# A change to a kernel

A Trainium2 kernel in raw Bass. Each change is traced through the code before it is run; then its result is given, and at the end why.

## The inputs

From the reference program:

~~~python
kernel_name = 'mk_xattn_ffn_d2_seqx_r4_8ab025'
~~~

The reference program's inputs, by name, type and shape:

~~~text
x: float32 [32, 112, 256]
ctx_1024: float32 [32, 375, 256]
L0_xattn_Wq: float32 [256, 1024]
L0_xattn_Wk: float32 [256, 1024]
L0_xattn_Wv: float32 [256, 1024]
L0_xattn_Wo: float32 [1024, 256]
L0_xattn_bo: float32 [256]
L0_ffn_w1: float32 [1024, 256]
L0_ffn_conv_w: float32 [1024, 1, 3]
L0_ffn_conv_b: float32 [1024]
L0_ffn_w2: float32 [256, 1024]
L1_xattn_Wq: float32 [256, 256]
L1_xattn_Wk: float32 [256, 256]
L1_xattn_Wv: float32 [256, 256]
L1_xattn_Wo: float32 [256, 256]
L1_xattn_q_norm_w: float32 [16]
L1_xattn_k_norm_w: float32 [16]
L1_ffn_w1: float32 [1024, 256]
L1_ffn_b1: float32 [1024]
L1_ffn_w2: float32 [256, 1024]
L1_ffn_b2: float32 [256]
~~~

## The kernel

This version passes the check below. Parts that the changes do not touch are left out, as marked.

~~~python
from contextlib import ExitStack
import numpy as np
import concourse.bass as bass
from concourse import mybir
F32 = mybir.dt.float32
F32R = mybir.dt.float32r
BF16 = mybir.dt.bfloat16
ALU = mybir.AluOpType
ACT = mybir.ActivationFunctionType
AX_X = mybir.AxisListType.X
P = 128
ROUND = 12582912.0
# ... lines 13 to 19 left out
class Steps:
# ... lines 21 to 30 left out
    def link(self, eng, ins):
        self.n += 1
        ins.then_inc(self.sem, 1)
        done = self.n if self.round is None else self.round * self.per + (self.base + self.n)
        eng.wait_ge(self.sem, done)
def xattn_ffn_kernel(nc, A, x3_dram, out):
    B, T, D = A["x"].shape
    S = A["ctx"].shape[2]
    INNER = A["wq0"].shape[1]
    F = A["f0w1T"].shape[1]
    H = 16
    DH0 = INNER // H
    DH1 = D // H
    DC = D // P
    IC = INNER // P
    FC = F // P
    KT = 3
    SK = S // KT
    SE = S + S % 2
    HT = 4
    SPLIT = 3
    assert SK * KT == S and SK <= P and IC == 8 and FC == 8 and DC == 2 and HT * T <= 512
# ... lines 53 to 56 left out
    assert B * D <= IC * SE + KT * INNER + 3 * KT * D and NCH * DC * CW <= 4 * DC * INNER
    G = H
    PAIRS = H // 2
    HEADS1 = [8 * c + n for c in range(DC) for n in (0, 4, 2, 6, 1, 5, 3, 7)]
    with ExitStack() as ctx:
        def sb(name, shape, dt=F32):
            return ctx.enter_context(nc.sbuf_tensor(name, shape, dt))
        def sem(name):
            return ctx.enter_context(nc.semaphore(name))
        ps = ctx.enter_context(nc.psum_tensor("ps", [P, 4, 512], F32))
        pt = ctx.enter_context(nc.psum_tensor("pt", [P, 2, 512], F32))
        pa = ctx.enter_context(nc.psum_tensor("pa", [P, 2, 512], F32))
        pt_b0, pt_b1 = (pt[:, n, :].bitcast(BF16) for n in range(2))
        pa_b0 = pa[:, 0, :].bitcast(BF16)
# ... lines 71 to 74 left out
        nhalf = sb("nhalf", [P, KT * H])
# ... lines 76 to 79 left out
        ropk = sb("ropk", [SK, KT, 2, DH1])
        nwq = sb("nwq", [T, 2, DH1])
        nwk = sb("nwk", [SK, 2, DH1])
# ... lines 83 to 120 left out
        k0_size, v0_size, k1_size = IC * SE, KT * INNER, KT * D
        room = sb("room", [P, k0_size + v0_size + 3 * k1_size])
        kT0 = room[:, 0:k0_size].rearrange("p (c s) -> p c s", c=IC)
        v0 = room[:, k0_size:k0_size + v0_size].rearrange("p (k n) -> p k n", k=KT)
        k1, k1a, k1b = (room[0:SK, k0_size + v0_size + n * k1_size:k0_size + v0_size + (n + 1) * k1_size]
                        .rearrange("p (k d) -> p k d", k=KT) for n in range(3))
# ... lines 127 to 139 left out
        probT = sb("probT", [SK, 8, KT, T])
# ... lines 141 to 146 left out
        oT = sb("oT", [P, IC, T], F32R)
        oT1 = sb("oT1", [P, DC, T])
# ... lines 149 to 169 left out
        krs = sb("krs", [SK, 3, KT * H])
# ... lines 171 to 174 left out
        v1 = sb("v1", [SK, KT, H // 2, 4, DH1])
# ... lines 176 to 184 left out
        outc = flat(probT)[0:T, 0:CH * D].rearrange("p (c d) -> p c d", c=CH)
# ... lines 186 to 188 left out
        hrel = [stage[n % 2][:, n // 2 * 2 * CW:(n // 2 + 1) * 2 * CW].rearrange("p (c n) -> p c n", c=2)
                for n in range(4)]
        hq3 = [flat(room, BF16)[:, n:n + HT * CW].rearrange("p (f n) -> p f n", f=HT)
               for room, n in ((q_room, 0), (q_room, HT * CW), (hp, 0), (hq3_room, 0))]
        hidden_a = [ps[:, 0:2, 0:CW], ps[:, 2:4, 0:CW], pt[:, 0:2, 0:CW]]
        hidden_b = hidden_a[0:2]
        mxh = flat(th)[:, 0:NCH * FC].rearrange("p (c f) -> p c f", f=FC)
        row2 = flat(th)[0:T, NCH * FC:NCH * FC + 2 * D].rearrange("p (n d) -> p n d", n=2)
        dg2 = flat(z)[:, 2 * B:2 * B + 2 * D].rearrange("p (n d) -> p n d", n=2)
        stage_half, hi_half, lo_half = ([v[:, :, n * INNER // 2:(n + 1) * INNER // 2] for n in range(2)]
                                        for v in (stage[0].rearrange("p (c n) -> p c n", c=DC), wk0[0], wk0[1]))
        names = (
# ... lines 201 to 207 stand in the diff
            "k1_sq k1_var k1_rope k1T_ready k1T_sb wo1_ready x3_ready x3_out dve_steps pool_steps "
            "dve_end wT_ready wT_sb rstd3 g_ready g_used x3_in x3_last scales3 xn3_ready xq3_ready xq3T_ready xq3T_sb hA_ready "
            "hA_max row_ready row_sb hB_ready hB_relu hB_q o3_ready o3_scaled x3b_ready o3_sum o3_low o3_high"
        ).split()
        s = {n: sem(n) for n in names}
        block = ctx.enter_context(nc.Block())
        AHEAD = 2
        ROWS = ((0, 64), (64, T))
        LEAD = 4
        def v0_bank(i):
            return (ps[0:SK, 1, :], ps[0:SK, 2, :], ps[0:SK, 3, :], ps[0:SK, 3, :], pt[0:SK, 1, :], pa[0:SK, 0, :])[i]
        OPENING, MIDDLE, CLOSING = range(3)
        def pair_of(i, part):
            if part == OPENING:
                return 0, i
            if part == CLOSING:
                return 1, i
            if i < LEAD:
                return 0, i
# ... lines 227 to 232 stand in the diff
        def _(sp):
            def load_w(dst, src, name):
                sp.dma_start(dst, src).then_inc(s[name], 16)
            def load_ctx(k):
                sp.dma_start(craw[:], A["ctx"][k].rearrange("(c p) s -> p c s", p=P)).then_inc(s["ctx_in"], 16)
            def load_x(k):
                sp.dma_start(xin[:], A["x"][k]).then_inc(s["x_in"], 16)
            wk0_half = [A["wk0"].rearrange("(c p) n -> p c n", p=P)[:, :, n * INNER // 2:(n + 1) * INNER // 2] for n in range(2)]
            load_w(stage_half[0], wk0_half[0], "wk0_in")
            load_ctx(0)
            load_w(stage_half[1], wk0_half[1], "wk0b_in")
            load_w(ident[:], A["ident"], "ident_ready")
# ... lines 245 to 263 left out
            def next_inputs(k):
# ... lines 265 to 267 left out
                sp.wait_ge(s["xbo_ready"], k)
# ... lines 269 to 281 left out
            def load_rows(first, end, name):
                sp.dma_start(x3_all[:, first:end, :], x3_rows[:, first:end, :]).then_inc(s[name], 16)
            sp.wait_ge(s["x3_out"], 16 * (B - 1) + 16)
            sp.wait_ge(s["pv"], at(0, CLOSING, B - 1))
# ... lines 286 to 300 left out
        def _(pe):
            TERMS = [(l, r, c) for l, r in ((1, 0), (0, 1), (0, 0)) for c in range(DC)]
            def exact3(dst, left, right, first=0, end=len(TERMS)):
                for n, (l, r, c) in list(enumerate(TERMS))[first:end]:
# ... lines 305 to 313 left out
            def k0_terms(j, first=0, end=len(TERMS)):
                return exact3(ps[:, (j + 1) % 4, 0:SE], lambda l, c: wk0[l][:, c, j * P:(j + 1) * P],
                              lambda r, c: cT[r][:, c, :], first, end)
            def v0_proj(k, pieces):
                for i in pieces:
                    if i < 3:
                        pe.wait_ge(s["k0_sb"], k * IC + (i + 5))
                    elif i == 3:
                        pe.wait_ge(s["v0_sb"], k * 6 + 3)
                    v0_terms(i).then_inc(s["v0_ready"], 1)
            def v0_terms(i, first=0, end=len(TERMS)):
                t, half = i // 2, i % 2
                return exact3(v0_bank(i), lambda l, c: cT[l][:, c, t * SK:(t + 1) * SK],
                              lambda r, c: wv0[r][:, c, half * 512:(half + 1) * 512], first, end)
# ... lines 328 to 333 left out
            def q0_proj(k, g, heads=range(HT)):
# ... lines 335 to 340 left out
                if HT - 1 in heads:
                    last.then_inc(s["q0_ready"], 1)
            def scores(i, part, b):
                layer, p = pair_of(i, part)
                if part != OPENING or i >= 2:
                    pe.wait_ge(s["exped"], at(i - 1, part, b))
                j = p - (IC - SPLIT)
                if layer == 0 and part == MIDDLE and j >= 0:
                    pe.wait_ge(s["k0_lo"], b * (SPLIT + 1) + (SPLIT + 1))
# ... lines 350 to 354 left out
                    last.then_inc(s["scores"], 1)
                    return
                if layer == 1 and p >= HT:
# ... lines 358 to 361 left out
                            last = pe.matmul(ps[0:T, 2 * (i % 2) + n, 0:SE], q[rows, h % 4, :], k1_split[rows, e, :],
                                             start=(e == 1), stop=(e == 0 and q is q1_hi))
                    last.then_inc(s["scores"], 1)
                    return
                for n in range(2):
                    if layer == 0:
                        r = DH0 * n
                        q, k = q0[r:r + DH0, p, :], kT0[r:r + DH0, p, 0:S]
                    else:
                        h = HEADS1[2 * p + n]
                        r = 64 * (h % 8 // 4)
                        q, k = q1[r:r + 64, h % 4, :], kT1[r:r + 64, 0, 0:S]
# ... lines 374 to 379 stand in the diff
                    pe.wait_ge(s["normed"], 2 * at(i, part, b) + 2)
                    pe.matmul(pt[:, 0, 511:512], identb[0:64, :], identb[0:64, 0:1], start=True, stop=True)
                    for n in range(2):
# ... lines 383 to 399 stand in the diff
                p = pair_of(i, part)[1]
                pe.wait_ge(s["pT_even"], at(i + 1, part, b))
                pe.wait_ge(s["pT_odd"], at(i + 1, part, b))
                for t in range(KT):
                    for n in range(2):
                        r = DH0 * n
                        h = 2 * p + n
                        last = pe.matmul(pa[r:r + DH0, p // HT, (p % HT) * T:(p % HT + 1) * T],
                                         v0[0:SK, t, h * DH0:(h + 1) * DH0], probT[:, 2 * (i % 4) + n, t, :],
                                         start=(t == 0), stop=(t == KT - 1))
                last.then_inc(s["pv"], 1)
            def values1(i, part, b):
                p = pair_of(i, part)[1]
                pe.wait_ge(s["pT_even"], at(i + 2, part, b))
                pe.wait_ge(s["pT_odd"], at(i + 2, part, b))
                for t in range(KT):
                    for n in range(4):
                        pair, odd = HEADS1[2 * p + n] // 2, HEADS1[2 * p + n] % 2
                        r = 32 * (pair % 4)
                        vals = v1[:, t, pair, 2 * odd:2 * odd + 2, :].rearrange("p a e -> p (a e)")
                        last = pe.matmul(pa[r:r + 32, 1, (pair // 4) * T:(pair // 4 + 1) * T], vals,
                                         probT[:, (2 * (i % 4) + n) % 8, t, :],
                                         start=(odd == 0 and t == 0), stop=(odd == 1 and t == KT - 1))
                last.then_inc(s["pv"], 2)
            def kv1_proj(b, t):
# ... lines 425 to 436 stand in the diff
                    if half == 1 and o is oT_lo:
                        pe.wait_ge(s["o_lo"], b * 2 + 2)
                    for j in range(HT * half, HT * half + HT):
                        last = pe.matmul(pa[0:T, 0, 0:D], o[:, j, :], w[:, j, :], start=(j == 0 and w is wo0_lo),
                                         stop=(j == IC - 1 and o is oT_lo))
                if half == 1:
                    last.then_inc(s["wo_ready"], 1)
            def query_turn(b, c):
                pe.wait_ge(s["q1_norm"], b * DC + (c + 1))
                pe.transpose(pa[:, 1, c * T:(c + 1) * T], q1b[:, c * P:(c + 1) * P], ident[0:T, 0:T])\
                    .then_inc(s["q1T_ready"], 1)
            def attention(part, b):
                count = G if part == MIDDLE else PAIRS
                for i in range(count):
                    if part == MIDDLE and pair_of(i + AHEAD, part) == (1, 0):
                        pe.wait_ge(s["q1_sb"], b + 1)
                    if part != OPENING and pair_of(i + AHEAD, part) == (1, HT):
                        pe.wait_ge(s["k1_lo"], b * 2 + 2)
                    if i + AHEAD < count:
                        scores(i + AHEAD, part, b)
                    if part == MIDDLE and i == 0:
                        pe.wait_ge(s["q1_rope"], b + 1)
                        pe.wait_ge(s["q1_sq"], b + 1)
                        v0_proj(b + 1, [5])
                        query_turn(b, 0)
                    if part == MIDDLE and i == 1:
                        pe.wait_ge(s["v0_sb"], b * 6 + 11)
                    if i >= 1:
                        turn(i - 1, part, b)
                    if part == MIDDLE and i == 3:
                        query_turn(b, 1)
# ... lines 468 to 474 stand in the diff
                        pe.wait_ge(s["v0_sb"], 6)
                    if i >= 3 and i % 2 == 1 and pair_of(i - 3, part)[0] == 0:
                        values0(i - 3, part, b)
                        values0(i - 2, part, b)
                    if i >= 3 and pair_of(i - 3, part) in ((1, 0), (1, 2), (1, 4), (1, 6)):
                        values1(i - 3, part, b)
                    if part != CLOSING and i >= count - 2:
                        k = 0 if part == OPENING else b + 1
                        if i == count - 2:
                            pe.wait_ge(s["exped"], at(count - 1, part, b))
                            if part == OPENING:
                                pe.wait_ge(s["w_lo"], 4)
                                pe.wait_ge(s["late_in"], 64)
                        kv1_proj(k, i - (count - 2))
                if part != CLOSING:
                    pe.wait_ge(s["exped"], at(count, part, b))
                    kv1_proj(k, 2)
                if part == MIDDLE:
                    wo1_product(b)
                turn(count - 1, part, b)
                if part == CLOSING:
                    values1(PAIRS - 2, part, b)
                    wo1_product(b)
                else:
                    values0(count - 2, part, b)
                    if part == OPENING:
                        pe.wait_ge(s["wo0_lo"], 1)
                    wo0_product(k, 0)
            def rest(b, last_batch):
                values0(G - 1, MIDDLE, b - 1)
                if not last_batch:
                    pe.wait_ge(s["kv1_sb"], b * KT + KT)
# ... lines 507 to 523 left out
                pe.matmul(pa[:, 1, 0:T], ones[0:T, :], diag[:], start=True, stop=True).then_inc(s["rb_ready"], 1)
# ... lines 525 to 527 left out
                for j in range(FC):
                    for c in range(DC):
                        last = pe.matmul(pt[:, j // HT, (j % HT) * T:(j % HT + 1) * T], f0w1[:, c, j * P:(j + 1) * P],
# ... lines 531 to 540 left out
                for j in range(FC):
                    if j % HT == 0:
                        pe.wait_ge(s["y_ready"], b * 2 + (j // HT + 1))
                    last = pe.transpose(pa[0:T, j // HT, (j % HT) * P:(j % HT + 1) * P], th[:, j, :], ident[:])
# ... lines 545 to 561 left out
                for c in range(DC):
                    for t in range(KT):
                        last = pe.transpose(pa[:, c, t * SK:(t + 1) * SK], k1b[:, t, c * P:(c + 1) * P],
                                            ident[0:SK, 0:SK])
                    last.then_inc(s["k1T_ready"], 1)
                for j in range(FC):
                    if j % HT == 0:
                        pe.wait_ge(s["hqT_sb"], b * 2 + (j // HT + 1))
                    last = pe.matmul(pt[0:T, 0, 0:D], hqT[:, j, :], f0w2[:, j, :], start=(j == 0), stop=(j == FC - 1))
                last.then_inc(s["ffn_ready"], 1)
                if not last_batch:
                    pe.wait_ge(s["q0_sb"], b * 2 + 3)
                    scores(0, MIDDLE, b)
# ... lines 575 to 578 left out
                for c in range(DC):
                    last = pe.transpose(pt[:, 0, c * T:(c + 1) * T], xn[:, c * P:(c + 1) * P], ident[0:T, 0:T])
# ... lines 581 to 585 left out
                for c in range(DC):
                    last = pe.matmul(pa[0:T, 0, 0:D], xn2T[:, c, :], wq1[:, c, :], start=(c == 0), stop=(c == DC - 1))
                last.then_inc(s["q1_ready"], 1)
                if not last_batch:
                    v0_terms(4, 0, 2)
                    pe.wait_ge(s["v0_sb"], b * 6 + 10)
                    pe.wait_ge(s["q0_sb"], b * 2 + 4)
                    scores(1, MIDDLE, b)
                    v0_terms(4, 2).then_inc(s["v0_ready"], 1)
                else:
# ... lines 596 to 601 left out
                    for i in range(AHEAD):
                        scores(i, CLOSING, b)
            def idle_products(count, bank):
                for _ in range(count):
                    pe.matmul(bank, wv0[0][:, 0, 0:P], cT[0][:, 0, :], start=True, stop=True)
            def weight_sum(n):
                pe.wait_ge(s["wsum_ready"], n + 1)
                pe.matmul(pa[:, 1, n:n + 1], ones[:], wmean[:, n:n + 1], start=True, stop=True)\
# ... lines 610 to 627 left out
            pe.wait_ge(s["q0_sb"], 2)
            pe.wait_ge(s["v0_sb"], 5)
            for i in range(AHEAD):
                scores(i, OPENING, 0)
            idle_products(12, pt[:, 0, 0:SE])
            attention(OPENING, 0)
            pe.wait_ge(s["w_quant"], 2)
            with pe.Fori(0, B - 1) as b:
                rest(b, False)
                attention(MIDDLE, b)
            rest(B - 1, True)
            attention(CLOSING, B - 1)
# ... lines 640 to 650 left out
            pe.transpose(pt[0:1, 0, 0:T], t8[0:T, 0, 0:1], ident[0:T, 0:T]).then_inc(s["g_ready"], 1)
            pe.wait_ge(s["g_used"], 2)
            pe.matmul(pt[:, 1, 0:1], ones[0:1, :], t8[0:1, 1, 0:1], start=True, stop=True).then_inc(s["g_ready"], 1)
# ... lines 654 to 680 left out
            idle_products(14, pa[:, 1, 0:SE])
            pe.wait_ge(s["g_used"], 3)
            pe.transpose(pt[0:1, 0, 0:P], t8[:, 2, 0:1], ident[:]).then_inc(s["g_ready"], 1)
            pe.wait_ge(s["g_used"], 4)
            pe.matmul(pt[:, 1, 0:1], ones[0:1, :], t8[0:1, 3, 0:1], start=True, stop=True).then_inc(s["g_ready"], 1)
# ... lines 686 to 690 left out
            def second(c, n):
# ... lines 692 to 695 left out
                dst = (pt if n < 2 else pa)[0:T, n % 2, 0:D]
# ... lines 697 to 705 left out
            for n in range(2):
                last = pe.matmul(pa[0:T, n, 0:D], ones[:, 0:T], dg2[:, n, :], start=True, stop=True)
            last.then_inc(s["row_ready"], 1)
            pe.wait_ge(s["row_sb"], 2)
            for c in range(NCH):
                for n in range(4):
                    if n < 3 and c + 1 < NCH:
                        hidden_again(c + 1, n + 1)
                    elif n == 3 and c + 2 < NCH:
# ... lines 715 to 717 left out
        def _(act):
            def copy(dst, src):
                return act.activation(dst, src, ACT.Copy)
            def ctx_hi(k):
                act.wait_ge(s["ctx_in"], k * 16 + 16)
                copy(cT[0][:, :, 0:S], craw[:]).then_inc(s["cT_hi"], 1)
            def k0_copy(k, pieces):
                for j in pieces:
                    act.wait_ge(s["k0_ready"], k * IC + (j + 1))
                    copy(kT0[:, j, :], ps[:, (j + 1) % 4, 0:SE]).then_inc(s["k0_sb"], 1)
            def x0_copy(k):
                act.wait_ge(s["xT0_ready"], k + 1)
                copy(xn0T[:], ps[:, 0, 0:DC * T].rearrange("p (c t) -> p c t", c=DC)).then_inc(s["xT0_sb"], 1)
            def v0_copy(k, pieces):
                for i in pieces:
                    act.wait_ge(s["v0_ready"], k * 6 + (i + 1))
                    copy(v0[0:SK, i // 2, (i % 2) * 512:(i % 2 + 1) * 512], v0_bank(i))\
                        .then_inc(s["v0_sb"], 1)
            def turned(i, part, b):
                if by_rows(i, part):
                    act.wait_ge(s["pT"], 2 * at(i, part, b) + 2)
                    copy(probT[:, 2 * (i % 4):2 * (i % 4) + 2, :, 0:64],
                         pt[0:SK, 0, 0:2 * KT * 64].rearrange("p (n k t) -> p n k t", n=2, k=KT))\
# ... lines 741 to 747 stand in the diff
                act.wait_ge(s["maxed"], at(i + 1, part, b))
                if part != OPENING or i >= 4:
                    act.wait_ge(s["pT"], 2 * at(i - 3, part, b))
                for n in range(2):
                    g = layer * H + 2 * p + n
                    ins = act.activation(prob(i, n), ps[0:T, 2 * (i % 2) + n, 0:S], ACT.Exp, bias=nmx[:, g:g + 1],
                                         accum_out=rsum[:, g:g + 1])
                ins.then_inc(s["exped"], 1)
            def weight_shift(n):
                act.wait_ge(s["w_clip"], n + 1)
                act.activation(flat((f0w1, f0w2)[n], BF16), stage[1 - n], ACT.Identity, bias=whole[:, 1:2])\
                    .then_inc(s["w_quant"], 1)
            def kv1_copy(b, t):
                act.wait_ge(s["kv1_ready"], b * KT + (t + 1))
                copy(k1[:, t, :], ps[0:SK, t, 0:D])
                act.activation(k1a[:, t, :], ps[0:SK, t, 0:D], ACT.Square)
                copy(v1[:, t, :, 0:4:3, :], ps[0:SK, t, D:2 * D].rearrange("p (j o e) -> p j o e", o=2, e=DH1))\
                    .then_inc(s["kv1_sb"], 1)
            def attention(part, b):
                count = G if part == MIDDLE else PAIRS
                k = 0 if part == OPENING else b + 1
                for i in range(count):
                    if part == OPENING and i in (1, 5):
                        weight_shift(i // 5)
                    if part == OPENING and i == 3:
                        weight_round(1)
                    if part == OPENING and i == 6:
                        act.wait_ge(s["wo0_in"], 16)
# ... lines 776 to 785 stand in the diff
                        exps(i + AHEAD, part, b)
                        if part == MIDDLE and i == 0:
                            v0_copy(b + 1, [5])
                        if part == MIDDLE and i == 3:
# ... lines 790 to 795 stand in the diff
                if part != CLOSING:
                    kv1_copy(k, 2)
                else:
                    o1_copy(part, b)
            def query_upper(b):
                act.wait_ge(s["q0_sb"], b * 2 + 4)
                copy(q0_hi[:], q0[:, IC - SPLIT:IC, :]).then_inc(s["k0_hi"], 1)
            def key_upper(b, j):
                act.wait_ge(s["k0_sb"], b * IC + 2 * IC)
                copy(k0_split[j][:, 0, :], kT0[:, IC - SPLIT + j, :]).then_inc(s["k0_hi"], 1)
            def key1_upper(b):
                act.wait_ge(s["k1T_sb"], b * DC + DC)
                copy(k1_split[:, 0, :], kT1[:, 1, :]).then_inc(s["k1_hi"], 1)
            def query_copies(b):
                act.wait_ge(s["q1T_ready"], b * DC + DC)
# ... lines 811 to 819 stand in the diff
                act.wait_ge(s["pv"], at(G, MIDDLE, b - 1))
                copy(oT[:, HT:IC, :], pa[:, 1, 0:HT * T].rearrange("p (j t) -> p j t", j=HT)).then_inc(s["o_sb"], 1)
                if not last_batch:
                    k0_copy(b + 1, range(0, 4))
                act.wait_ge(s["xqT_ready"], b + 1)
                copy(xqT[:], pt_b0[:, 0:DC * T].rearrange("p (c t) -> p c t", c=DC)).then_inc(s["xqT_sb"], 1)
                act.wait_ge(s["rb_ready"], b + 1)
                copy(rb[:], pa[:, 1, 0:T]).then_inc(s["rb_sb"], 1)
                if not last_batch:
                    k0_copy(b + 1, [4])
                for j in range(FC):
                    if j % HT == 0:
# ... lines 832 to 846 left out
                act.activation(hr[:, F // 2:F], pa[0:T, 1, :], ACT.Copy, scale=am[:, 4:5]).then_inc(s["hr_ready"], 1)
# ... lines 848 to 851 left out
                for n, bank in enumerate((pt_b0, pt_b1)):
                    act.wait_ge(s["hqT_ready"], b * 2 + (n + 1))
                    copy(hqT[:, HT * n:HT * n + HT, :], bank[:, 0:HT * T].rearrange("p (c t) -> p c t", c=HT))\
                        .then_inc(s["hqT_sb"], 1)
                for c in range(DC):
                    act.wait_ge(s["k1T_ready"], b * DC + (c + 1))
                    copy(kT1[:, c, 0:S], pa[:, c, 0:S]).then_inc(s["k1T_sb"], 1)
# ... lines 859 to 863 left out
                copy(xn2T[:], pt[:, 0, 0:DC * T].rearrange("p (c t) -> p c t", c=DC)).then_inc(s["xn2T_sb"], 1)
                if not last_batch:
                    exps(0, MIDDLE, b)
                act.wait_ge(s["q1_read"], b + 1)
                act.activation(qsq, pa[0:T, 0, 0:D], ACT.Square, scale=st[:, 2, 2:3]).then_inc(s["q1_sq"], 1)
                if not last_batch:
                    exps(1, MIDDLE, b)
                    v0_copy(b + 1, [4])
                else:
                    query_copies(b)
                    for i in range(AHEAD):
                        exps(i, CLOSING, b)
# ... lines 876 to 880 left out
            copy(hi_half[0], stage_half[0]).then_inc(s["w_hi"], 1)
# ... lines 882 to 884 left out
            copy(hi_half[1], stage_half[1]).then_inc(s["w_hi"], 1)
            act.wait_ge(s["wv0_in"], 16)
            copy(flat(wv0[0], F32R), stage[1]).then_inc(s["w_hi"], 1)
            k0_copy(0, range(4))
            act.wait_ge(s["wkv1_in"], 16)
            copy(flat(wkv1[0], F32R), stage[0][:, 0:DC * 2 * D]).then_inc(s["w_hi"], 1)
# ... lines 891 to 896 left out
            for i in range(AHEAD):
                exps(i, OPENING, 0)
            attention(OPENING, 0)
            with act.Fori(0, B - 1) as b:
                rest(b, False)
                attention(MIDDLE, b)
            rest(B - 1, True)
            attention(CLOSING, B - 1)
            for n, w in enumerate((f1w1, f1w2)):
                for c in range(DC):
                    act.wait_ge(s["wT_ready"], 2 * n + c + 1)
                    src = ps[:, 2 * n + c, :].bitcast(BF16)
                    if n == 0:
                        copy(w[:, c, :], src).then_inc(s["wT_sb"], 1)
                    else:
                        copy(w[:, :, c * P:(c + 1) * P], src.rearrange("p (f d) -> p f d", f=FC))\
# ... lines 913 to 919 left out
            def xqT3_copy(c):
                act.wait_ge(s["xq3T_ready"], c + 1)
                copy(xqT3[:, bass.ds(c, 1), :, :].rearrange("p a d n -> p (a d) n"),
# ... lines 923 to 948 left out
            copy(row2[:], pa[0:T, 0:2, 0:D]).then_inc(s["row_sb"], 1)
# ... lines 950 to 953 left out
        def _(dve):
# ... lines 955 to 957 left out
            def q0_copy(k, g):
                dve.wait_ge(s["q0_ready"], k * 2 + (g + 1))
                dve.tensor_scalar(q0[:, HT * g:HT * g + HT, :],
                                  ps[:, g + 1, 0:HT * T].rearrange("p (j t) -> p j t", j=HT),
                                  DH0 ** -0.5, None, ALU.mult).then_inc(s["q0_sb"], 1)
            def carry_wait():
                dve.tensor_copy(am[:, 7:8], nhalf[0:T, 0:1])
            def moments(src, n, k):
                link(dve.bn_stats(st[:, n, 2:8], src))
                carry_wait()
                dve.bn_aggr(st[:, n, 0:2], st[:, n, 2:8]).then_inc(s[f"var{n}"], 1)
            def normalise(dst, src, n, k):
                dve.wait_ge(s[f"rstd{n}"], k + 1)
                return dve.tensor_scalar(dst, src, st[:, n, 0:1], st[:, n, 2:3], ALU.subtract, ALU.mult)
            def centre(dst, src, n, k):
                dve.wait_ge(s[f"var{n}"], k + 1)
                link(dve.tensor_scalar(dst, src, st[:, n, 0:1], None, ALU.subtract))
            def turned(i, part, b):
# ... lines 976 to 986 stand in the diff
                g = layer * H + 2 * p
                dve.wait_ge(s["scores"], at(i + 1, part, b))
                top = dve.tensor_reduce(nmx[:, g:g + 2], ps[0:T, 2 * (i % 2):2 * (i % 2) + 2, 0:S], AX_X, ALU.max,
                                        negate=True)
                top.then_inc(s["maxed"], 1)
            def row_sum(i, part, b):
                layer, p = pair_of(i, part)
                g = layer * H + 2 * p
                dve.wait_ge(s["exped"], at(i + 1, part, b))
                dve.reciprocal(rinv[:, g:g + 2], rsum[:, g:g + 2]).then_inc(s["recip"], 1)
            def query_masks(b):
                dve.wait_ge(s["q1T_ready"], b * DC + 1)
                dve.tensor_tensor(q1[:], pa[:, 1, 0:T].unsqueeze(1).to_broadcast([P, 4, T]),
                                  mask1[:].unsqueeze(2).to_broadcast([P, 4, T]), ALU.mult).then_inc(s["q1_sb"], 1)
            def key1_rest(b):
                dve.wait_ge(s["k1T_sb"], b * DC + DC)
                dve.wait_ge(s["k1_hi"], b + 1)
                dve.tensor_tensor(k1_split[:, 1, :], kT1[:, 1, :], k1_split[:, 0, :].bitcast(F32), ALU.subtract)\
                    .then_inc(s["k1_lo"], 1)
            def query1_rest(b):
                dve.wait_ge(s["q1T_ready"], b * DC + DC)
                dve.wait_ge(s["q1_sb_act"], b + 1)
                for m in range(4):
                    ins = dve.scalar_tensor_tensor(q1_lo[:, m, :], pa[:, 1, T:2 * T], mask1[:, m:m + 1],
                                                   q1_hi[:, m, :].bitcast(F32), ALU.mult, ALU.subtract)
                ins.then_inc(s["k1_lo"], 1)
# ... lines 1013 to 1017 left out
            def query_scale(b, c):
                dve.wait_ge(s["q1_rope"], b + 1)
                dve.wait_ge(s["q1_rstd"], b * DC + (c + 1))
                half = q1b[:, c * P:(c + 1) * P].rearrange("p (h e) -> p h e", e=DH1)
                dve.tensor_tensor(half, half, qrs[:, 2, 8 * c:8 * c + 8].unsqueeze(2).to_broadcast([T, 8, DH1]),
                                  ALU.mult).then_inc(s["q1_norm"], 1)
            def query_rest(b):
                dve.wait_ge(s["k0_hi"], b * (SPLIT + 1) + (SPLIT + 1))
                dve.wait_ge(s["q0_sb"], b * 2 + 4)
                dve.tensor_tensor(q0_lo[:], q0[:, IC - SPLIT:IC, :], q0_hi[:].bitcast(F32), ALU.subtract)\
                    .then_inc(s["k0_lo"], 1)
            def key_rest(b, j):
                dve.wait_ge(s["k0_hi"], b * (SPLIT + 1) + (j + 1))
# ... lines 1031 to 1037 stand in the diff
            def k1_squares(b, t):
                dve.wait_ge(s["kv1_sb"], b * KT + (t + 1))
                dve.tensor_reduce(krs[:, 0, t * H:(t + 1) * H], k1a[:, t, :].rearrange("p (h e) -> p h e", e=DH1),
                                  AX_X, ALU.add).then_inc(s["k1_sq"], 1)
            def quantise(dst, src, tmp, b):
                link(dve.tensor_reduce(am[:, 0:1], src, AX_X, ALU.max, apply_absolute_value=True))
                dve.wait_ge(s["rstd1"], b + 1)
                link(dve.tensor_scalar(am[:, 0:1], am[:, 0:1], st[:, 1, 2:3], A8_EPS, ALU.mult, ALU.max))
                link(dve.reciprocal(am[:, 1:2], am[:, 0:1]))
                link(dve.tensor_scalar(am[:, 1:2], am[:, 1:2], st[:, 1, 2:3], 127.0, ALU.mult, ALU.mult))
                link(dve.tensor_scalar(tmp, src, am[:, 1:2], ROUND, ALU.mult, ALU.add))
                return dve.tensor_scalar(dst, tmp, ROUND, 127.0, ALU.subtract, ALU.min)
            def ternary(n, part):
# ... lines 1051 to 1055 left out
                elif part == 1:
                    dve.wait_ge(s["wsum_done"], n + 1)
                    link(dve.tensor_scalar(wmean[:, m:m + 1], pa[:, 1, n:n + 1], 1.0 / (F * D), 1e-5, ALU.mult,
# ... lines 1059 to 1063 left out
            def x3_step(n, b):
# ... lines 1065 to 1068 left out
                elif n == 1:
                    dve.wait_ge(s["x3_ready"], b + 2)
                    dve.tensor_reduce(mx3[:, bass.ds(b, 1)], x3[:], AX_X, ALU.max)
                elif n == 2:
                    link(dve.bn_stats(st[:, 3, 2:8], x3[:]))
                elif n == 3:
# ... lines 1075 to 1078 left out
            def scales(n, part):
# ... lines 1080 to 1087 left out
                elif part == 1:
# ... lines 1089 to 1092 left out
            def attention(part, b, last_middle=False):
                count = G if part == MIDDLE else PAIRS
                k = 0 if part == OPENING else b + 1
                for i in range(count):
                    if part == OPENING and i == count - 1:
# ... lines 1098 to 1100 left out
                    if part == OPENING and i in (1, 2, 4):
                        ternary(1, (1, 2, 4).index(i))
                    if i + AHEAD < count:
                        row_max(i + AHEAD, part, b)
                    if part == MIDDLE and i == 0:
                        query_scale(b, 0)
                    if i + 1 < count:
                        row_sum(i + 1, part, b)
                    if part == MIDDLE and i == 0:
                        query_masks(b)
                    if i >= 1:
                        turned(i - 1, part, b)
                    if part == MIDDLE and i == 1:
                        query_scale(b, 1)
                    if part == CLOSING and i == 0:
# ... lines 1116 to 1127 stand in the diff
                    k1_squares(k, 1)
                turned(count - 1, part, b)
                if last_middle:
                    scales(0, 1)
                if part != CLOSING:
                    k1_squares(k, 2)
                    dve.wait_ge(s["k1_sq"], k * KT + KT)
                    dve.tensor_scalar(krs[:, 1, :], krs[:, 0, :], 1.0 / DH1, RMS_EPS, ALU.mult, ALU.add)\
                        .then_inc(s["k1_var"], 1)
                if part == MIDDLE:
                    for n in range(5):
                        x3_step(n, b)
            def rest(b, last_batch):
                values_lo(b, 1)
# ... lines 1142 to 1148 left out
                dve.wait_ge(s["wo_ready"], b + 1)
                dve.wait_ge(s["xbo_ready"], b + 1)
                dve.tensor_tensor(x1[:], pa[0:T, 0, 0:D], xbo[:], ALU.add).then_inc(s["x1_ready"], 1)
                dve.wait_ge(s["x1_ready"], b + 1)
# ... lines 1153 to 1161 left out
                dve.wait_ge(s["hp_zero"], b + 1)
                for n in range(2):
                    dve.wait_ge(s["h_ready"], b * 2 + (n + 1))
                    dve.tensor_tensor(hp[:, HT * n:HT * n + HT, 1:T + 1],
                                      pt[:, n, 0:HT * T].rearrange("p (j t) -> p j t", j=HT),
# ... lines 1167 to 1179 left out
                for n in range(2):
                    dve.wait_ge(s["tanh_ready"], b * 2 + (n + 1))
                    half = slice(HT * n * T, (HT * n + HT) * T)
                    dve.scalar_tensor_tensor(flat(th)[:, half], flat(th)[:, half], 1.0, flat(z)[:, half], ALU.add,
                                             ALU.mult).then_inc(s["y_ready"], 1)
                for n, m in ((0, 3), (1, 6)):
                    dve.wait_ge(s["yT_ready"], b * 2 + (n + 1))
                    ins = dve.tensor_reduce(am[:, m:m + 1], pa[0:T, n, :], AX_X, ALU.max, apply_absolute_value=True)
# ... lines 1188 to 1195 left out
                link(dve.tensor_scalar(hr[:, lo], pa[0:T, 0, :], am[:, 4:5], ROUND, ALU.mult, ALU.add))
# ... lines 1197 to 1207 left out
                dve.scalar_tensor_tensor(x2[:], pt[0:T, 0, 0:D], am[:, 5:6], x1[:], ALU.mult, ALU.add)\
# ... lines 1209 to 1213 left out
                if not last_batch:
                    row_max(0, MIDDLE, b)
# ... lines 1216 to 1220 left out
                if not last_batch:
                    row_sum(0, MIDDLE, b)
                dve.wait_ge(s["q1_ready"], b + 1)
                dve.wait_ge(s["rstd2"], b + 1)
                dve.scalar_tensor_tensor(q1b[:].rearrange("p (h e) -> p h e", h=H),
                                         pa[0:T, 0, 0:D].rearrange("p (h e) -> p h e", h=H), st[:, 2, 2:3],
                                         ropq[:, 0:1, :].to_broadcast([T, H, DH1]), ALU.mult, ALU.mult)
                q = pa[0:T, 0, 0:D].rearrange("p (h o e) -> p h o e", h=H, o=2)
# ... lines 1229 to 1235 left out
                if not last_batch:
                    row_max(1, MIDDLE, b)
                else:
# ... lines 1239 to 1241 left out
                    for i in range(AHEAD):
                        row_max(i, CLOSING, b)
                    row_sum(0, CLOSING, b)
# ... lines 1245 to 1284 left out
            for i in range(AHEAD):
                row_max(i, OPENING, 0)
            row_sum(0, OPENING, 0)
            attention(OPENING, 0)
            with dve.Fori(0, B - 2) as b:
                step.begin(b)
                rest(b, False)
                attention(MIDDLE, b)
# ... lines 1293 to 1295 left out
            attention(MIDDLE, B - 2, True)
            rest(B - 1, True)
            attention(CLOSING, B - 1)
# ... lines 1299 to 1308 left out
            def spread(n):
                dve.wait_ge(s["g_ready"], 2 * n + 1)
                width = T if n == 0 else P
                dve.tensor_reduce(t8[0:1, 2 * n + 1, 0:1], pt[0:1, 0, 0:width], AX_X, ALU.max)\
# ... lines 1313 to 1336 left out
            link(dve.tensor_scalar(t8[:, 13, 0:1], pt[:, 1, 0:1], U8_EPS, 1.0 / 255.0, ALU.max, ALU.mult))
# ... lines 1338 to 1371 left out
            link(dve.tensor_scalar(t8[:, 14, 0:1], pt[:, 1, 0:1], U8_EPS, 1.0 / 255.0, ALU.max, ALU.mult))
# ... lines 1373 to 1384 left out
            def scale_out(c, n):
# ... lines 1386 to 1388 left out
                dve.tensor_tensor(scaled[:, 2 * n:2 * n + 2, :], (pt, pa)[n][0:T, :, 0:D],
# ... lines 1390 to 1408 left out
        def _(pool):
# ... lines 1410 to 1418 left out
            def add_bias(k):
                pool.wait_ge(s["x_in"], k * 16 + 16)
                pool.tensor_tensor(xbo[:], xin[:], bo[:], ALU.add).then_inc(s["xbo_ready"], 1)
            def attention(part, b, first, end):
                for i in range(first, end):
                    layer, p = pair_of(i, part)
                    pool.wait_ge(s["recip"], at(i + 1, part, b))
                    for n in range(2):
                        g = layer * H + 2 * p + n
                        pool.tensor_tensor(prob(i, n), prob(i, n), rinv[:, g:g + 1].to_broadcast([T, S]),
                                           ALU.mult).then_inc(s["normed"], 1)
                    if part == OPENING and i == 5 or part == MIDDLE and i == LEAD + PAIRS:
                        pool.memset(hp[:, :, 0:T + 2:T + 1], 0.0).then_inc(s["hp_zero"], 1)
            def rest(b, last_batch):
# ... lines 1433 to 1436 left out
                for t in range(KT):
                    if t == KT - 1 and not last_batch:
                        ctx_lo(b + 1)
                    pool.wait_ge(s["k1_sq"], b * KT + (t + 1))
                    pool.tensor_tensor(heads(k1b[:, t, :]), heads(k1[:, t, :]),
                                       ropk[:, t, 0:1, :].to_broadcast([SK, H, DH1]), ALU.mult)
                    for e, o in ((lo, hi), (hi, lo)):
                        ins = pool.tensor_tensor(heads(k1a[:, t, :], e), heads(k1[:, t, :], o),
                                                 ropk[:, t, 1:2, e].to_broadcast([SK, H, DH1 // 2]), ALU.mult)
# ... lines 1446 to 1451 left out
                step.link(pool, pool.tensor_tensor(krs[:, 2, :], krs[:, 1, :], nhalf[0:SK, :], ALU.pow))
                pool.wait_ge(s["y_ready"], b * 2 + 2)
                keys = k1b.rearrange("p k (h e) -> p (k h) e", e=DH1)
                pool.tensor_tensor(keys, keys, krs[:, 2, :].unsqueeze(2).to_broadcast([SK, KT * H, DH1]), ALU.mult)\
                    .then_inc(s["k1_rope"], 1)
                if not last_batch:
                    pool.wait_ge(s["x1_ready"], b + 1)
# ... lines 1459 to 1464 left out
                part = CLOSING if last_batch else MIDDLE
# ... lines 1466 to 1474 left out
                attention(part, b, 0 if last_batch else 1, PAIRS if last_batch else G)
# ... lines 1476 to 1481 left out
            attention(OPENING, 0, 0, PAIRS)
# ... lines 1483 to 1492 left out
            with pool.Fori(0, NCH) as c:
                for n in range(2):
                    half = slice(2 * n, 2 * n + 2)
                    pool.wait_ge(s["o3_sum"], c * 2 + (n + 1))
                    pool.tensor_tensor(x3n[:, half, :], x3_all[:, bass.ds(c * CH + 2 * n, 2), :],
# ... lines 1498 to 1501 left out
                    pool.tensor_tensor(outc[:, half, :], scaled[:, half, :], x3n[:, half, :], ALU.add)\
# ... lines 1503 to 1509 left out
def kernel(x, ctx_1024, L0_xattn_Wq, L0_xattn_Wk, L0_xattn_Wv, L0_xattn_Wo, L0_xattn_bo, L0_ffn_w1, L0_ffn_conv_w,
# ... lines 1511 to 1514 left out
    B, T, D = x.shape
    S = ctx_1024.shape[1]
    F = L0_ffn_w1.shape[0]
    H, KT = 16, 3
# ... lines 1519 to 1523 left out
        both = np.stack([w, np.concatenate([w[DH1 // 2:], w[:DH1 // 2]])])
# ... lines 1525 to 1528 left out
    ropk = _rope_table(1000.0, np.arange(S), DH1).reshape(KT, S // KT, 2, DH1).swapaxes(0, 1)
    arrays = {
# ... lines 1531 to 1537 left out
        "nwq": norm_rows(L1_xattn_q_norm_w, T), "nwk": norm_rows(L1_xattn_k_norm_w, S // KT),
# ... lines 1539 to 1554 left out
~~~

## The check

Each version is built for the chip and then run in the instruction-level simulator with its race detector on. The run must end, and the outputs must be finite and agree with the reference within bounds. A version can fail by a data race, a semaphore race, a deadlock, NaN or inf, wrong values, a read of memory that it has not written, or a refusal by the build. The simulator fills memory that was never written with NaN and refuses most reads of bytes that still belong to an earlier tile.

## Change 1, to the kernel above

~~~diff
--- before.py
+++ after.py
@@ -201,7 +201,7 @@
             "const_in wk0_in wk0b_in wv0_in wkv1_in f0w1_in f0w2_in late_in w_hi w_lo ident_ready zeros_ready "
             "wsum_ready wsum_done w_scale w_round w_clip w_quant wo0_in wo0_hi wo0_lo f1w1_in f1w2_in "
             "x_in ctx_in cT_hi cT_lo k0_ready k0_sb v0_ready v0_sb var0 rstd0 xn0_ready xT0_ready xT0_sb "
-            "q0_ready q0_sb k0_hi k0_lo k1_hi k1_lo hp_zero xbo_ready scores maxed exped recip normed pT pT_even pT_odd pv o_sb o_lo wo_ready x1_ready "
+            "q0_ready q0_sb k0_hi k0_lo k1_hi k1_lo hp_zero xbo_ready scores maxed exped recip normed pT pT_even pT_odd pv o_sb o1_sb o_lo wo_ready x1_ready "
             "var1 rstd1 xq_ready diag_ready xqT_ready rb_ready xqT_sb rb_sb kv1_ready kv1_sb h_ready h_sb conv0 "
             "conv_ready tanh_ready y_ready yT_ready am_ready hr_ready hq_ready hqT_ready hqT_sb ffn_ready x2_ready "
             "var2 rstd2 xn2_ready xn2T_ready xn2T_sb q1_ready q1_sq q1_var q1_rstd q1_read q1_rope q1_norm q1T_ready q1_sb q1_sb_act "
@@ -227,6 +227,14 @@
             return (1, i - LEAD) if i < LEAD + PAIRS else (0, i - PAIRS)
         def by_rows(i, part):
             return i % 2 == 1 and i + 1 + AHEAD < (G if part == MIDDLE else PAIRS)
+        def third_room(i, part):
+            first = LEAD + 2 if part == MIDDLE else 0
+            return part != OPENING and by_rows(i, part) and first < i < first + PAIRS - 2
+        pt_upper = pt[0:SK, 0, 0:2 * KT * 64]
+        def pt_lower(i, part):
+            return (pa[0:SK, 0, :] if third_room(i, part) else pt[0:SK, 1, :])[:, 0:2 * KT * (T - 64)]
+        def whole_bank(i, n, part):
+            return 1 - n if third_room(i - 1, part) else n
         def at(i, part, b):
             return i if part == OPENING else b * G + (PAIRS + i)
         @block.sync
@@ -374,6 +382,8 @@
                     last = pe.matmul(ps[0:T, 2 * (i % 2) + n, 0:S], q, k, start=True, stop=True)
                 last.then_inc(s["scores"], 1)
             def turn(i, part, b):
+                if part == MIDDLE and third_room(i, part):
+                    pe.wait_ge(s["o_lo"], b * 2 + 3)
                 if by_rows(i, part):
                     pe.wait_ge(s["pT_even"], at(i, part, b))
                     pe.wait_ge(s["pT_odd"], at(i, part, b))
@@ -383,17 +393,20 @@
                         for t in range(KT):
                             for bank, (r, e) in enumerate(ROWS):
                                 col = (n * KT + t) * (e - r)
-                                last = pe.transpose(pt[0:SK, bank, col:col + e - r],
+                                last = pe.transpose((pt_upper, pt_lower(i, part))[bank][:, col:col + e - r],
                                                     prob(i, n)[r:e, t * SK:(t + 1) * SK], ident[r:e, r:e])
                                 if n == 1 and t == KT - 1:
                                     last.then_inc(s["pT"], 1)
                     return
                 for n in range(2):
                     pe.wait_ge(s["normed"], 2 * at(i, part, b) + n + 1)
-                    if part != OPENING or i >= 1:
+                    if third_room(i - 1, part):
+                        pe.wait_ge(s["pT_even"], at(i - 1 + n, part, b))
+                        pe.wait_ge(s["pT_odd"], at(i - 1, part, b))
+                    elif part != OPENING or i >= 1:
                         pe.wait_ge(s["pT_odd" if n else "pT_even"], at(i, part, b))
                     for t in range(KT):
-                        last = pe.transpose(pt[0:SK, n, t * T:(t + 1) * T],
+                        last = pe.transpose(pt[0:SK, whole_bank(i, n, part), t * T:(t + 1) * T],
                                             prob(i, n)[:, t * SK:(t + 1) * SK], ident[0:T, 0:T])
                     last.then_inc(s["pT"], 1)
             def values0(i, part, b):
@@ -425,12 +438,12 @@
                 exact3(ps[0:SK, t, :], lambda l, c: cT[l][:, c, t * SK:(t + 1) * SK],
                        lambda r, c: wkv1[r][:, c, :]).then_inc(s["kv1_ready"], 1)
             def wo1_product(b):
-                pe.wait_ge(s["o_sb"], b * 3 + 3)
+                pe.wait_ge(s["o1_sb"], b + 1)
                 for c in range(DC):
                     last = pe.matmul(ps[0:T, 3, 0:D], oT1[:, c, :], wo1[:, c, :], start=(c == 0), stop=(c == DC - 1))
                 last.then_inc(s["wo1_ready"], 1)
             def wo0_product(b, half):
-                pe.wait_ge(s["o_sb"], b * 3 + (half + 1))
+                pe.wait_ge(s["o_sb"], b * 2 + (half + 1))
                 if half == 0:
                     pe.wait_ge(s["o_lo"], b * 2 + 1)
                 for o, w in ((oT, wo0_lo), (oT, wo0_hi), (oT_lo, wo0_hi)):
@@ -468,7 +481,7 @@
                     if part == MIDDLE and i == 3:
                         pe.wait_ge(s["v0_sb"], b * 6 + 12)
                     if part == MIDDLE and pair_of(i - 3, part) == (0, HT):
-                        pe.wait_ge(s["o_sb"], b * 3 + 3)
+                        pe.wait_ge(s["o1_sb"], b + 1)
                     if part == OPENING and i == 2:
                         weight_sum(1)
                     if part == OPENING and i == 3:
@@ -741,7 +754,7 @@
                         .then_inc(s["pT_even"], 1)
                 else:
                     act.wait_ge(s["pT"], 2 * at(i, part, b) + 1)
-                    copy(probT[:, 2 * (i % 4), :, :], pt[0:SK, 0, 0:KT * T].rearrange("p (k t) -> p k t", k=KT))\
+                    copy(probT[:, 2 * (i % 4), :, :], pt[0:SK, whole_bank(i, 0, part), 0:KT * T].rearrange("p (k t) -> p k t", k=KT))\
                         .then_inc(s["pT_even"], 1)
             def exps(i, part, b):
                 layer, p = pair_of(i, part)
@@ -776,10 +789,8 @@
                         copy(wo0_hi[:], stage[1].rearrange("p (c n) -> p c n", c=IC)).then_inc(s["wo0_hi"], 1)
                     if part == MIDDLE and i == LEAD + PAIRS + 2:
                         o1_copy(part, b)
-                    if part != CLOSING and i == count - 2:
-                        act.wait_ge(s["pv"], at(count - HT, part, b))
-                        copy(oT[:, 0:HT, :], pa[:, 0, 0:HT * T].rearrange("p (j t) -> p j t", j=HT))\
-                            .then_inc(s["o_sb"], 1)
+                    if part == OPENING and i == count - 2:
+                        o0_copy(at(HT, part, b))
                     if i >= 1:
                         turned(i - 1, part, b)
                     if i + AHEAD < count:
@@ -790,6 +801,8 @@
                             query_copies(b)
                         if part == MIDDLE and i == 4:
                             query_upper(b)
+                        if part == MIDDLE and i == 5:
+                            o0_copy(at(HT, part, b))
                     elif part != CLOSING:
                         kv1_copy(k, i - (count - 2))
                 turned(count - 1, part, b)
@@ -811,9 +824,12 @@
                 for m in range(4):
                     ins = act.activation(q1_hi[:, m, :], pa[:, 1, T:2 * T], ACT.Copy, scale=mask1[:, m:m + 1])
                 ins.then_inc(s["q1_sb_act"], 1)
+            def o0_copy(done):
+                act.wait_ge(s["pv"], done)
+                copy(oT[:, 0:HT, :], pa[:, 0, 0:HT * T].rearrange("p (j t) -> p j t", j=HT)).then_inc(s["o_sb"], 1)
             def o1_copy(part, b):
                 act.wait_ge(s["pv"], at(PAIRS + (LEAD if part == MIDDLE else 0), part, b))
-                copy(oT1[:], pa[:, 1, 0:DC * T].rearrange("p (j t) -> p j t", j=DC)).then_inc(s["o_sb"], 1)
+                copy(oT1[:], pa[:, 1, 0:DC * T].rearrange("p (j t) -> p j t", j=DC)).then_inc(s["o1_sb"], 1)
             def rest(b, last_batch):
                 if not last_batch:
                     ctx_hi(b + 1)
@@ -976,11 +992,11 @@
                 dve.wait_ge(s["pT"], 2 * at(i, part, b) + 2)
                 if by_rows(i, part):
                     dve.tensor_copy(probT[:, 2 * (i % 4):2 * (i % 4) + 2, :, 64:T],
-                                    pt[0:SK, 1, 0:2 * KT * (T - 64)].rearrange("p (n k t) -> p n k t", n=2, k=KT))\
+                                    pt_lower(i, part).rearrange("p (n k t) -> p n k t", n=2, k=KT))\
                         .then_inc(s["pT_odd"], 1)
                 else:
                     dve.tensor_copy(probT[:, 2 * (i % 4) + 1, :, :],
-                                    pt[0:SK, 1, 0:KT * T].rearrange("p (k t) -> p k t", k=KT))\
+                                    pt[0:SK, whole_bank(i, 1, part), 0:KT * T].rearrange("p (k t) -> p k t", k=KT))\
                         .then_inc(s["pT_odd"], 1)
             def row_max(i, part, b):
                 layer, p = pair_of(i, part)
@@ -1031,7 +1047,7 @@
                 dve.tensor_tensor(k0_split[j][:, 1, :], kT0[:, IC - SPLIT + j, :], k0_split[j][:, 0, :].bitcast(F32),
                                   ALU.subtract).then_inc(s["k0_lo"], 1)
             def values_lo(b, half):
-                dve.wait_ge(s["o_sb"], b * 3 + (half + 1))
+                dve.wait_ge(s["o_sb"], b * 2 + (half + 1))
                 part = slice(HT * half, HT * half + HT)
                 dve.tensor_tensor(oT_lo[:, part, :], pa[:, half, 0:HT * T].rearrange("p (j t) -> p j t", j=HT),
                                   oT[:, part, :].bitcast(F32), ALU.subtract).then_inc(s["o_lo"], 1)
@@ -1116,12 +1132,15 @@
                         key1_rest(b)
                     if part == MIDDLE and i == 4 or part == CLOSING and i == 0:
                         query1_rest(b)
-                    if part == MIDDLE and i == 5:
+                    if part == MIDDLE and i == 10:
                         query_rest(b)
+                    if part == MIDDLE and i == 6:
+                        values_lo(k, 0)
                 if part == OPENING:
                     dve.wait_ge(s["w_quant"], 2)
                 if part != CLOSING:
-                    values_lo(k, 0)
+                    if part == OPENING:
+                        values_lo(k, 0)
                     k1_squares(k, 0)
                     if last_middle:
                         scales(0, 0)
~~~

### Trace

1. Hunks in order.
   - `names`: adds `o1_sb`.
   - Helpers: adds `third_room`, `pt_upper`, `pt_lower` and `whole_bank`, which choose among pt banks 0 and 1 and pa bank 0.
   - `turn`: adds a wait on `o_lo`, new destinations, and new waits on `pT_even`/`pT_odd`.
   - `wo1_product` and the PE wait at pair (0, HT): move to `o1_sb`. `wo0_product`: `o_sb` stride goes 3 to 2.
   - ACT `turned`: the bank follows `whole_bank`. `o0_copy` moves to MIDDLE i = 5. `o1_copy` increments `o1_sb`.
   - DVE `turned`: same banks. `values_lo`: stride 2, moved to MIDDLE i = 6. `query_rest`: i = 5 to i = 10.

2. Constants: G = 16, PAIRS = 8, LEAD = 4, AHEAD = 2, HT = 4. In MIDDLE, at(i) = 16b + 8 + i. `by_rows` is true for odd i with i + 3 < 16, so 1, 3, 5, 7, 9, 11. `third_room` needs 6 < i < 12, which gives 7, 9, 11. In CLOSING `by_rows` gives 1 and 3, and 0 < i < 6 keeps both. For i - 1 = -1, `first < i` is false, so turn 0 is normal. OPENING has none.

3. `o_sb` counts. OPENING's `o0_copy` gives 1, rest(b)'s upper copy gives 2b+2, and MIDDLE's `o0_copy` gives 2b+3. `values_lo(b, 1)` waits 2b+2 and `values_lo(b+1, 0)` waits 2(b+1)+1 = 2b+3. `wo0_product` waits the same values. `o1_sb` gets one increment per batch, MIDDLE i = 14 or the end of CLOSING, and both users wait b+1. The counts agree.

4. Does the early `o0_copy` see finished sums, and can it block? It waits pv >= at(4) = 16b+12. PE runs `values0(0)` and `values0(1)` at i = 3, `values0(2)` and `values0(3)` at i = 5. These need only `turned(3)`, done at loop 4. ACT reaches the copy in loop 5 after `turned(4)` and `exps(7)`, whose scores PE issues at the start of loop 5. No cycle forms.

5. Does it overwrite oT[:, 0:4] while the old batch is needed? The old lower half is read by `wo0_product(b, 0)` at the end of the previous part. PE issues that before the values behind the awaited pv count, and the Trainium skill's TensorE page says matmuls complete in program order. `values_lo(b, 0)` was covered by PE's `o_lo` wait. The second product reads j = 4..7 only.

6. Is pa bank 0 free for turn 7? `pe.wait_ge(s["o_lo"], b * 2 + 3)` matches the count: 1 from OPENING, 2b+2 from rest(b), 2b+3 from the moved `values_lo`. DVE performs that in loop 6, after `turned(5)`. PE needs it in loop 8, so DVE is not held by turn 7. v0 piece 5 used this bank earlier and was copied before `values0(0)` through `v0_sb`. `wo0_product(b+1, 0)` writes it after the turn-11 reader, which later turns wait for.

7. `query_rest` at i = 10: its `k0_lo` increment is needed by `scores(13)`, issued in PE loop 11. DVE loop 10 needs `scores(12)`, the exps of 11 and turn 9, all available without `scores(13)`. q0 is next overwritten by DVE in a later rest. Any unprinted alias of q0_lo cannot be judged.

8. Bank ownership from turn 6 on.
   - Turn 6: n0 in pt0 (ACT reads), n1 in pt1 (DVE reads).
   - Turn 7 waits both counters at(7). Upper in pt0 (ACT), lower in pa0 (DVE).
   - Turn 8: `whole_bank` returns 1 - n. n0 goes to pt1, whose last reader is DVE `turned(6)`; the wait `pT_odd >= at(7)` covers it. n1 goes to pt0, last read by ACT `turned(7)`; `pT_even >= at(i - 1 + n)` = at(8) covers it.
   - Turn 9 waits both at(9), which covers both readers of turn 8.
   - Turn 10 n0 to pt1, last read by ACT `turned(8)`; `pT_even >= at(9)` covers it. Turns 11 and 12 repeat the pattern.

9. What happens on leaving the swap? Turn 12 has third_room(11) true, so n0 is in pt1 (ACT reads) and n1 in pt0 (DVE reads through `whole_bank(12, 1)` = 0). Turn 13 has by_rows(13) false, as 16 < 16 fails, and third_room(12) false because 12 is even. So `whole_bank(13, 0)` = 0: n0 writes pt0. Its wait is the `elif`: `s["pT_odd" if n else "pT_even"]` with n = 0, thus pT_even >= at(13). That is ACT's copy of pt1 for turn 12. The reader of pt0 is DVE, which reports on `pT_odd`.

10. Does another wait order DVE `turned(12)` before turn 13 n0?
    - normed >= 2·at(13)+1 needs recip >= at(14), from `row_sum(13)`, in DVE loop 12. `turned(12)` runs in DVE loop 13, after `row_max(15)` and `row_sum(14)`.
    - Between the turns PE runs `values1(10)`, whose waits are `pT_even` and `pT_odd` >= at(12), meaning `turned(11)`.
    - PE loop 14 issues no scores, since 16 < 16 fails, and its kv1 work follows the turn.
    - ACT's copy of n0 waits only pT >= 2·at(12)+1 and knows nothing of DVE's `turned(12)`.
    Nothing orders the write of pt0 by PE after the read of pt0 by DVE.

11. CLOSING repeats it: turn 4 follows third_room(3), so its n1 sits in pt0 for DVE. Turn 5 is whole and normal and writes pt0 after `pT_even` only. The intervening `values1` in PE loop 5 covers `turned(3)`. The hole is in the steady pattern, not an edge of one batch. The Trainium skill's PSUM page says a TensorE write against a VectorE read in the same bank and quadrant collides, and asks for a semaphore guard by bank.

12. Weighing: the counters, the moved copies and pa bank 0 hold. The handover from swapped to normal banks at MIDDLE turn 12 to 13 leaves pt bank 0 written by PE while DVE may still read the n = 1 transpose. The forecast is a data race, first met in MIDDLE of batch 0. Wrong values would be only a consequence of it.

Verdict before the run: it fails with a data race (chance of passing: 5 in 100).

### Result

The version failed with a data race.

~~~text
PsumBankConflict: PSUM bank conflict (core 0): PE WRITE(pt) and the earlier DVE READ(pt) both use PSUM bank 4, partitions 0-31, and nothing orders them: the earlier instruction is DVE instruction #184 and engine PE is only synchronized with DVE instructions through #181.
Prior Instruction I-3837 : DVE TensorCopy wait:S[pT]>=R[DVE_tmp_3834] out=[dt.float32@probT_set+336:[[2688, 125], [1, 336]]] in=[dt.float32@pt_set:[[1024, 125], [1, 336]]]  update:S[pT_odd]++1
Current Instruction I-1243 :  PE Matmult wait:S[pT_even]>=R[PE_tmp_1164] out=[dt.float32@pt_set:[[1024, 125], [1, 112]]] in=[dt.float32@ident_set:[[128, 112], [1, 112]], dt.float32@prob_set+750:[[1500, 112], [1, 125]]] start_tensor_calc=True stop_tensor_calc=True is_transpose=True tile_size=(128, 128) tile_position=(0, 0) 
~~~

## Trying a fix

Step 9 found it. The message's PE Matmult, the whole transpose after the swap, waits only `S[pT_even]`, while DVE #184 reads bank 4 (`pt` bank 0) and reports on `pT_odd`; PE is synchronized only through DVE #181. Step 11's CLOSING turn 5 takes the same repair.

~~~diff
--- before.py
+++ after.py
@@ -404,4 +404,6 @@
                         pe.wait_ge(s["pT_even"], at(i - 1 + n, part, b))
                         pe.wait_ge(s["pT_odd"], at(i - 1, part, b))
+                    elif third_room(i - 2, part):
+                        pe.wait_ge(s["pT_even" if n else "pT_odd"], at(i, part, b))
                     elif part != OPENING or i >= 1:
                         pe.wait_ge(s["pT_odd" if n else "pT_even"], at(i, part, b))
~~~

The new branch is reached only by MIDDLE turn 13 and CLOSING turn 5. There n = 0 waits for the DVE reader of `pt` bank 0, and n = 1 for the ACT reader of bank 1. DVE reaches `turned(12)` with `scores(15)`, which PE issues before turn 13, so no cycle forms. No count changes. The remaining risk is an unprinted alias of `oT_lo` or `q0_lo`, whose writes moved. Chance of passing: 85 in 100.

The patched version passed the check.

The pass confirms that the new branch closes the reported conflict in the simulator (the patched version was not run on a chip). It cures the fault: each half now waits for the engine that last read its bank. The change stays whole; only the unsafe overlap of turn 13's n = 0 with `turned(12)`, and of its CLOSING counterpart, is given up. The CLOSING repair was not tested alone. The alias risk in the forecast was a guess at left-out lines.

## Why change 1 failed

A TensorE write to a PSUM bank has to be ordered after another engine's last read of the same bank and quadrant. Before the change every whole turn kept half n in bank n, so ACT's `pT_even` guarded bank 0 and DVE's `pT_odd` guarded bank 1. The Trainium skill's PSUM page says a TensorE write meeting a VectorE read in one bank and quadrant raises PSUM_COLLISION and can return wrong data, so a chip is exposed if they overlap (not run).

The trace in hindsight. The forecast of a data race was right. Steps 9 and 10 decided it and hold: the handover from turn 12 to turn 13, and the search for another wait on DVE, which ends at `turned(11)`. Step 11's CLOSING case follows from the same lines, but the message does not show it. The patched version keeps the moved copies, the new counts and the use of pa bank 0, so the check accepts them together. Step 7 left open a possible alias of `q0_lo` in unprinted lines; the pass speaks for it in the simulator only. Step 6 did not trace CLOSING's use of pa bank 0, which has no `o_lo` wait.

To carry over. When a change swaps which PSUM bank each half uses on some turns, check the first turn after the swap ends: its own wait, or a chain of earlier waits, must order the write after the last read of that bank. The semaphore usually paired with that half may count a different reader.
